# A change to a kernel

A Trainium2 kernel in Tile for eight cores. Each change is traced through the code before it is run; then its result is given, and at the end why.

## The inputs

From the reference program:

~~~python
kernel_name = 'mk_seq_postln_d1_jaxref_r8_a663a2'
~~~

The reference program's inputs, by name, type and shape, before any split over the cores:

~~~text
L0_attn_x: bfloat16 [1, 2048, 256]
L0_attn_Wq: bfloat16 [256, 256]
L0_attn_Wkv_down: bfloat16 [256, 64]
L0_attn_Wk_up: bfloat16 [64, 256]
L0_attn_Wv_up: bfloat16 [64, 256]
L0_ffn_gate_w: bfloat16 [16, 256]
L0_ffn_w1: bfloat16 [16, 176, 256]
L0_ffn_w2: bfloat16 [16, 256, 176]
L0_ffn_w3: bfloat16 [16, 176, 256]
L0_ffn_sw1: bfloat16 [352, 256]
L0_ffn_sw2: bfloat16 [256, 352]
L0_ffn_sw3: bfloat16 [352, 256]
~~~

## The kernel

This version passes the check below.

~~~python
import numpy as np
import ml_dtypes
import concourse.bass as bass
import concourse.tile as tile
from concourse import mybir
BF = mybir.dt.bfloat16
F32 = mybir.dt.float32
FR = mybir.dt.float32r
U32 = mybir.dt.uint32
ACT = mybir.ActivationFunctionType
ALU = mybir.AluOpType
ALL = [list(range(8))]
AXES = ("core_a", "core_b", "hbm")
SHIFT = 80.0
def input_shard_spec():
    return {
        "L0_attn_Wq": (None, AXES),
        "L0_attn_Wk_up": (None, AXES),
        "L0_attn_Wv_up": (None, AXES),
        "L0_ffn_w1": (AXES, None, None),
        "L0_ffn_w2": (AXES, None, None),
        "L0_ffn_w3": (AXES, None, None),
        "L0_ffn_sw1": (AXES, None),
        "L0_ffn_sw2": (None, AXES),
        "L0_ffn_sw3": (AXES, None),
    }
def _rope_table():
    freqs = 1.0 / 10000.0 ** (np.arange(0, 12, 2, dtype=np.float32) / 12)
    emb = np.arange(2048, dtype=np.float32)[:, None] * freqs[None, :].astype(np.float32)
    c, s = np.cos(emb), np.sin(emb)
    t = np.zeros((2048, 32), np.float32)
    t[:, :4] = 1.0
    t[:, 4:16:2] = c
    t[:, 5:16:2] = c
    t[:, 18:24] = -s
    t[:, 26:32] = s
    return np.ascontiguousarray(t.reshape(16, 128, 32).transpose(1, 0, 2))
def _selectors():
    e = np.zeros((3, 8, 128), np.int64)
    for r in range(8):
        e[0, r], e[1, r] = r, 8 + r
        e[2, r, 0:48], e[2, r, 48:96], e[2, r, 96:128] = r, 8 + r, 16
    e = e.reshape(-1)
    return (e[None, :] == np.arange(17)[:, None]).astype(ml_dtypes.bfloat16)
def kernel(tc, ins, outs):
    nc = tc.nc
    x = ins["L0_attn_x"]
    out = outs[0].rearrange("b s d -> (b s) d")
    xf = x.rearrange("b s d -> (b s) d")
    rope_d = nc.inline_tensor(_rope_table(), name="ropetab")
    sel_d = nc.inline_tensor(_selectors(), name="seltab")
    g_dram = [nc.dram_tensor(f"g_dram{i}", [16, n], BF) for i, n in enumerate((128, 64))]
    with (
        tc.sbuf_pool(name="const", bufs=1) as cp,
        tc.sbuf_pool(name="work", bufs=2) as wp,
        tc.sbuf_pool(name="pbuf", bufs=8) as ppool,
        tc.psum_pool(name="ps_s", bufs=3) as ps_s,
        tc.psum_pool(name="ps_o", bufs=2) as ps_o,
        tc.psum_pool(name="ps_m", bufs=2) as ps_m,
        tc.psum_pool(name="ps_y", bufs=1) as ps_y,
        tc.manual_schedule(engines={mybir.EngineType.PE, mybir.EngineType.Activation, mybir.EngineType.SP, mybir.EngineType.Pool, mybir.EngineType.DVE}),
    ):
        xT = cp.tile([128, 2, 2048], BF, name="xT")
        wd = cp.tile([128, 2, 64], BF, name="wd")
        nc.sync.dma_start(out=wd[:], in_=ins["L0_attn_Wkv_down"].rearrange("(h p) l -> p h l", p=128))
        wu = cp.tile([64, 64], BF, name="wu")
        nc.sync.dma_start(out=wu[:, 0:32], in_=ins["L0_attn_Wk_up"][:, :])
        nc.sync.dma_start(out=wu[:, 32:64], in_=ins["L0_attn_Wv_up"][:, :])
        wall = cp.tile([128, 2, 96], BF, name="wall")
        wlo = cp.tile([128, 2, 64], BF, name="wlo")
        nc.sync.dma_start_transpose(out=xT[:, :, 0:512], in_=xf[0:512, :])
        nc.scalar.dma_start(out=wall[:, :, 0:32], in_=ins["L0_attn_Wq"].rearrange("(h p) c -> p h c", p=128))
        rope = cp.tile([128, 16, 32], F32, name="rope")
        nc.sync.dma_start(out=rope[:, 0:4, :], in_=rope_d[:, 0:4, :])
        nc.sync.dma_start_transpose(out=xT[:, :, 512:1024], in_=xf[512:1024, :])
        nc.sync.dma_start(out=rope[:, 4:16, :], in_=rope_d[:, 4:16, :])
        for j in (2, 3):
            nc.sync.dma_start_transpose(out=xT[:, :, 512 * j:512 * j + 512], in_=xf[512 * j:512 * j + 512, :])
        nat = {}
        for nm, snm in (("w1", "sw1"), ("w3", "sw3")):
            t = cp.tile([128, 3, 256], BF, name=nm + "n")
            tl = cp.tile([12, 256], BF, name=nm + "l")
            w = ins["L0_ffn_" + nm]
            sh = ins["L0_ffn_" + snm]
            nc.sync.dma_start(out=t[:, 0:2, :], in_=w[:, 0:128, :].rearrange("e p d -> p e d"))
            nc.sync.dma_start(out=t[0:48, 2, :], in_=w[0, 128:176, :])
            nc.sync.dma_start(out=t[48:96, 2, :], in_=w[1, 128:176, :])
            nc.sync.dma_start(out=t[96:128, 2, :], in_=sh[0:32, :])
            nc.sync.dma_start(out=tl[:], in_=sh[32:44, :])
            nat[nm] = (t, tl)
        w2n = cp.tile([128, 2, 396], BF, name="w2n")
        for h in range(2):
            src = ins["L0_ffn_w2"][:, 128 * h:128 * h + 128, :].rearrange("e p i -> p e i")
            nc.sync.dma_start(out=w2n[:, h, 0:256].rearrange("p (e i) -> p e i", e=2), in_=src[:, :, 0:128])
            nc.sync.dma_start(out=w2n[:, h, 256:352].rearrange("p (e i) -> p e i", e=2), in_=src[:, :, 128:176])
        nc.sync.dma_start(out=w2n[:, :, 352:396], in_=ins["L0_ffn_sw2"].rearrange("(h p) i -> p h i", p=128))
        gw = cp.tile([16, 256], BF, name="gw")
        nc.sync.dma_start(out=gw[:], in_=ins["L0_ffn_gate_w"][:, :])
        pid = nc.sync.partition_id()
        xo = [cp.tile([n, 256], BF, name=f"xo{i}") for i, n in enumerate((128, 64, 64))]
        for t, (t0, n) in zip(xo, ((0, 128), (1024, 64), (1536, 64))):
            v = xf[t0:t0 + 8 * n, :].rearrange("(r p) d -> r p d", r=8)
            nc.sync.dma_start(out=t[:], in_=v[bass.ds(pid, 1)].rearrange("o p d -> (o p) d"))
        sel = cp.tile([17, 3072], BF, name="sel")
        nc.sync.dma_start(out=sel[:], in_=sel_d[:, :])
        idb = cp.tile([128, 128], BF, name="idb")
        idf = cp.tile([128, 128], F32, name="idf")
        nc.gpsimd.memset(idb[:], 1.0)
        nc.gpsimd.affine_select(idb[:], idb[:], pattern=[[-1, 128]], compare_op=ALU.is_equal, fill=0.0, base=0, channel_multiplier=1)
        qk = cp.tile([128, 16, 4, 64], BF, name="qk")
        nc.gpsimd.memset(qk[:, :, :, 48:64], 0.0)
        nc.gpsimd.memset(qk[:, :, 0:2, 48:49], -SHIFT)
        nc.gpsimd.memset(qk[:, :, 2:4, 48:50], 1.0)
        va = cp.tile([128, 16, 98], FR, name="va")
        vz = cp.tile([128, 49], F32, name="vz")
        nc.gpsimd.memset(vz[:], 0.0)
        nc.gpsimd.memset(vz[:, 16:17], 1.0)
        for h in range(2):
            nc.gpsimd.tensor_copy(va[:, :, 49 * h + 16:49 * h + 49], vz[:, 16:49].unsqueeze(1).broadcast_to([128, 16, 33]))
        nc.gpsimd.tensor_copy(idf[:], idb[:])
        iota = cp.tile([128, 16], F32, name="iota")
        nc.gpsimd.iota(iota[:], pattern=[[1, 16]], base=0, channel_multiplier=0, allow_small_or_imprecise_dtypes=True)
        mhalf = cp.tile([128, 1], F32, name="mhalf")
        nc.gpsimd.memset(mhalf[:], -0.5)
        gt = cp.tile([17, 64], BF, name="gt")
        gb = [cp.tile([128, 3, 8, n], BF, name=f"gb{i}") for i, n in enumerate((128, 64))]
        for i in range(2):
            nc.gpsimd.memset(gb[i][96:128, 2], 0.5)
        def fold_weights():
            pd = ps_m.tile([64, 256], BF, name="pd", tag="m")
            for h in range(2):
                nc.tensor.transpose(pd[:, 128 * h:128 * h + 128], wd[:, h, :], idb[:])
            wdT = cp.tile([64, 256], BF, name="wdT")
            nc.vector.tensor_copy(wdT[:], pd[:])
            pf = ps_m.tile([128, 2, 64], F32, name="pf", tag="m")
            for h in range(2):
                nc.tensor.matmul(pf[:, h, :], wdT[:, 128 * h:128 * h + 128], wu[:], start=True, stop=True)
            nc.vector.tensor_copy(wall[:, :, 32:96], pf[:])
            nc.vector.tensor_tensor(wlo[:], pf[:], wall[:, :, 32:96], ALU.subtract)
        pending = []
        def flush():
            todo = pending[:]
            pending.clear()
            for fn in todo:
                fn()
        qT = cp.tile([128, 2048], BF, name="qT")
        kT = cp.tile([128, 2048], BF, name="kT")
        def qkv(j):
            js = slice(4 * j, 4 * j + 4)
            pq = ps_m.tile([128, 4, 96], F32, name="pq", tag="m")
            for i in range(4):
                for h in range(2):
                    xt = xT[:, h, 512 * j + 128 * i:512 * j + 128 * i + 128]
                    nc.tensor.matmul(pq[:, i, :], xt, wall[:, h, :], start=h == 0, stop=False)
                    nc.tensor.matmul(pq[:, i, 32:96], xt, wlo[:, h, :], start=False, stop=h == 1)
            nc.scalar.copy(va[:, js, :].rearrange("p t (h c) -> p t h c", h=2)[:, :, :, 0:16], pq[:, :, 64:96].rearrange("p t (h c) -> p t h c", h=2))
            pending.append(lambda: rotate(j, pq))
        def rotate(j, pq):
            js = slice(4 * j, 4 * j + 4)
            src = pq[:, :, 0:64].rearrange("p t (h c) -> p t h c", h=4)
            a = wp.tile([128, 4, 4, 16], F32, name="ra")
            b = wp.tile([128, 4, 4, 16], F32, name="rb")
            tab = rope[:, js, :].unsqueeze(2)
            nc.vector.tensor_tensor(a[:], src, tab[:, :, :, 0:16].broadcast_to([128, 4, 4, 16]), ALU.mult)
            nc.vector.tensor_tensor(b[:, :, :, 0::2], src[:, :, :, 1::2], tab[:, :, :, 16:24].broadcast_to([128, 4, 4, 8]), ALU.mult)
            nc.vector.tensor_tensor(b[:, :, :, 1::2], src[:, :, :, 0::2], tab[:, :, :, 24:32].broadcast_to([128, 4, 4, 8]), ALU.mult)
            nc.vector.tensor_tensor(a[:], a[:], b[:], ALU.add)
            nc.vector.tensor_copy(qk[:, js, :, 0:16], a[:])
            nc.vector.tensor_tensor(qk[:, js, 0:2, 16:32], a[:, :, 0:2, :], qk[:, js, 0:2, 0:16], ALU.subtract)
            nc.vector.tensor_tensor(qk[:, js, 2:4, 32:48], a[:, :, 2:4, :], qk[:, js, 2:4, 0:16], ALU.subtract)
            dup = nc.scalar.copy if j == 0 else nc.vector.tensor_copy
            dup(qk[:, js, 0:2, 32:48], qk[:, js, 0:2, 0:16])
            dup(qk[:, js, 2:4, 16:32], qk[:, js, 2:4, 0:16])
        def qk_turn(j):
            pr = ps_m.tile([128, 2, 512], BF, name="pr", tag="m")
            for s in (1, 0):
                for i in range(4):
                    nc.tensor.transpose(pr[:, s, 128 * i:128 * i + 128], qk[:, 4 * j + i, 2 * s:2 * s + 2].rearrange("p h c -> p (h c)"), idb[:])
            def evac():
                nc.vector.tensor_copy(kT[:, 512 * j:512 * j + 512], pr[:, 1, :])
                (nc.scalar.copy if j == 0 else nc.vector.tensor_copy)(qT[:, 512 * j:512 * j + 512], pr[:, 0, :])
            pending.append(evac)
        o_send = [cp.tile([n, 8, 34], F32, name=f"o_send{i}") for i, n in enumerate((128, 64, 64))]
        o_recv = [cp.tile([n, 8, 34], F32, name=f"o_recv{i}") for i, n in enumerate((128, 64, 64))]
        class Block:
            def __init__(self, j):
                self.j = j
                self.groups = [[(4 * j + 1, 0, 384, 128), (4 * j + 3, 384, 128, 384)], [(4 * j + 2, 0, 256, 256)]]
                self.groups += [[(kb, 0, 512, 0)] for kb in range(4 * j, -1, -1)]
                self.count = [0, 0]
                self.total = 2 * (4 * j + 4)
                self.po = None
            def scores(self, g):
                j = self.j
                width = sum(s[2] for s in g)
                s_ps = [ps_s.tile([128, 512], F32, name="s_ps", tag="s") for _ in range(2)]
                for kb, off, w, qo in g:
                    for h in range(2):
                        nc.tensor.matmul(
                            s_ps[h][:, off:off + w],
                            kT[64 * h:64 * h + 50, 128 * kb:128 * kb + 128],
                            qT[64 * h:64 * h + 50, 512 * j + qo:512 * j + 512],
                            start=True, stop=True, tile_position=(64 * h, 0),
                        )
                ps = []
                for h in range(2):
                    p_sb = ppool.tile([128, 512], FR, name="p_sb", tag="p")
                    nc.scalar.activation(p_sb[:, 0:width], s_ps[h][:, 0:width], ACT.Exp, scale=0.25)
                    for kb, off, w, qo in g:
                        if kb >= 4 * j:
                            seg = p_sb[:, off:off + 128]
                            nc.gpsimd.affine_select(seg, seg, pattern=[[1, 128]], compare_op=ALU.is_ge, fill=0.0, base=0, channel_multiplier=-1)
                    ps.append(p_sb)
                return ps
            def values(self, g, ps):
                if self.po is None:
                    self.po = [ps_o.tile([49, 512], F32, name="po", tag="o") for _ in range(2)]
                for kb, off, w, qo in g:
                    for h in range(2):
                        for z in range(2):
                            nc.tensor.matmul(
                                self.po[z][:, qo:512],
                                va[64 * z:64 * z + 64, kb, 17 * h:17 * h + 49],
                                ps[h][64 * z:64 * z + 64, off:off + w],
                                start=self.count[z] == 0, stop=self.count[z] == self.total - 1,
                                tile_position=(64 * z, 0), skip_group_check=True,
                            )
                            self.count[z] += 1
            def evacuate(self):
                self.oa = wp.tile([49, 512], F32, name="oa")
                ob = wp.tile([49, 512], F32, name="ob")
                nc.scalar.copy(self.oa[:], self.po[0][:])
                nc.vector.tensor_copy(ob[:], self.po[1][:])
                self.ob = ob
                if self.j < 3:
                    pending.append(lambda: nc.vector.tensor_tensor(self.oa[:], self.oa[:], ob[:], ALU.add))
            def turn(self):
                j = self.j
                n = 128 if j < 2 else 64
                m = 512 // n
                ot = ps_m.tile([n, m, 64], F32, name="ot", tag="m")
                for i in range(m):
                    if j < 3:
                        nc.tensor.transpose(ot[:, i, 0:49], self.oa[:, n * i:n * i + n], idf[0:49, 0:49])
                    else:
                        for k, t in enumerate((self.oa, self.ob)):
                            nc.tensor.matmul(ot[:, i, 0:49], t[:, n * i:n * i + n], idf[0:49, 0:49], start=k == 0, stop=k == 1)
                dst = o_send[max(j - 1, 0)][:, (4 * j if j < 2 else 0):(4 * j + 4 if j < 2 else 8), :].rearrange("p s (h c) -> p s h c", h=2)
                src = ot[:].rearrange("p s (h c) -> p s h c", h=2)[:, :, :, 0:17]
                pending.append(lambda: nc.vector.tensor_copy(dst, src))
        def exchange(i):
            with tc.collective(replica_groups=ALL, shared_outs=[o_recv[i][:]], sems=1) as cc:
                (recv,) = cc.sems
                inc = cc.remote_dma_broadcast_einops(o_recv[i][:], o_send[i][:], remote_sem=recv, rearrange="R p S f -> S p R f")
                cc.wait_inc(recv, inc, acquire=[o_recv[i][:]])
        s13 = cp.tile([128, 2, 2, 396], BF, name="s13")
        s2 = cp.tile([128, 3, 256], BF, name="s2")
        s2l = cp.tile([12, 256], BF, name="s2l")
        w13 = cp.tile([128, 8, 2, 2, 396], BF, name="w13")
        w2T = cp.tile([128, 8, 3, 256], BF, name="w2T")
        w2L = cp.tile([96, 256], BF, name="w2L")
        gT = cp.tile([128, 2, 16], BF, name="gT")
        w13L = cp.tile([128, 2, 2, 8, 12], BF, name="w13L")
        def turn_w13(k):
            t, tl = nat[("w1", "w3")[k]]
            pw = ps_m.tile([128, 2, 512], BF, name="pw", tag="m")
            for h in range(2):
                for c in range(3):
                    nc.tensor.transpose(pw[:, h, 128 * c:128 * c + 128], t[:, c, 128 * h:128 * h + 128], idb[:])
                nc.tensor.transpose(pw[:, h, 384:396], tl[:, 128 * h:128 * h + 128], idb[0:12, 0:12])
            pending.append(lambda: nc.vector.tensor_copy(s13[:, k], pw[:, :, 0:396]))
        def turn_w2():
            pw = ps_m.tile([128, 4, 256], BF, name="pw2", tag="m")
            for h in range(2):
                for c in range(3):
                    nc.tensor.transpose(pw[:, c, 128 * h:128 * h + 128], w2n[:, h, 128 * c:128 * c + 128], idb[:])
                nc.tensor.transpose(pw[0:12, 3, 128 * h:128 * h + 128], w2n[:, h, 384:396], idb[:])
            pending.append(lambda: nc.vector.tensor_copy(s2[:], pw[:, 0:3, :]))
            pending.append(lambda: nc.vector.tensor_copy(s2l[:], pw[0:12, 3, :]))
        def gather_w2():
            pg = ps_m.tile([128, 2, 16], BF, name="pg", tag="m")
            for h in range(2):
                nc.tensor.transpose(pg[:, h, :], gw[:, 128 * h:128 * h + 128], idb[0:16, 0:16])
            nc.vector.tensor_copy(gT[:], pg[:])
            with tc.collective(replica_groups=ALL, shared_outs=[w2T[:], w2L[:]], sems=1) as cc:
                (recv,) = cc.sems
                inc = cc.remote_dma_broadcast_einops(w2T[:].rearrange("p r c d -> p r (c d)"), s2[:].rearrange("p c d -> p (c d)"), remote_sem=recv, repeat="R p f -> S p R f")
                inc += cc.remote_dma_broadcast_einops(w2L[:], s2l[:], remote_sem=recv, repeat="R p f -> S (R p) f")
                cc.wait_inc(recv, inc, acquire=[w2T[:], w2L[:]])
        def gather_w13():
            with tc.collective(replica_groups=ALL, shared_outs=[w13[:]], sems=1) as cc:
                (recv,) = cc.sems
                inc = cc.remote_dma_broadcast_einops(w13[:].rearrange("p r a h c -> p r (a h c)"), s13[:].rearrange("p a h c -> p (a h c)"), remote_sem=recv, repeat="R p f -> S p R f")
                cc.wait_inc(recv, inc, acquire=[w13[:]])
        def leftover_w13():
            nc.gpsimd.tensor_copy(w13L[:], w13[:, :, :, :, 384:396].rearrange("p r k h c -> p k h r c"))
        def layernorm(dst, src, n, later=False):
            st = wp.tile([128, 6], F32, name="st")
            nc.vector.bn_stats(st[0:n], src)
            mv = wp.tile([128, 2], F32, name="mv")
            nc.vector.bn_aggr(mv[0:n], st[0:n])
            ve = wp.tile([128, 1], F32, name="ve")
            nc.vector.tensor_scalar(ve[0:n], mv[0:n, 1:2], 1e-5, None, ALU.add)
            rs = wp.tile([128, 1], F32, name="rs")
            nc.gpsimd.tensor_tensor(rs[0:n], ve[0:n], mhalf[0:n], ALU.pow)
            fin = lambda: nc.vector.tensor_scalar(dst, src, mv[0:n, 0:1], rs[0:n], ALU.subtract, ALU.mult)
            pending.append(fin) if later else fin()
        def w13c(k, c, h):
            return w13[:, c % 8, k, h, 128 * (c // 8):128 * (c // 8) + 128] if c < 24 else w13L[:, k, h].rearrange("p r c -> p (r c)")
        class Piece:
            def __init__(self, i):
                self.i, self.n = i, (128, 64, 64)[i]
                n = self.n
                self.base = (0, 1024, 1536)[i]
                self.x1 = cp.tile([n, 256], F32, name=f"x1_{i}")
                self.xh = cp.tile([128, 2, n], BF, name=f"xh_{i}")
                self.hT = cp.tile([128, 25, n], BF, name=f"hT_{i}")
                self.fs = cp.tile([n, 256], BF, name=f"fs_{i}")
                self.fr = cp.tile([n, 8, 256], BF, name=f"fr_{i}")
                self.y = None
            def norm(self):
                n, i = self.n, self.i
                o = o_recv[i][:].rearrange("p r (h c) -> p r h c", h=2)
                rl = wp.tile([n, 8, 2, 1], F32, name=f"rl{i}", bufs=1)
                nc.vector.reciprocal(rl[:], o[:, :, :, 16:17])
                xr = wp.tile([n, 256], F32, name=f"xr{i}", bufs=1)
                nc.vector.tensor_tensor(xr[:].rearrange("p (r h c) -> p r h c", r=8, h=2), o[:, :, :, 0:16], rl[:].broadcast_to([n, 8, 2, 16]), ALU.mult)
                nc.vector.tensor_tensor(xr[:], xr[:], xo[i][:], ALU.add)
                layernorm(self.x1[:], xr[:], n, True)
            def turn(self):
                n = self.n
                px = ps_m.tile([128, 2, 128], F32, name="px", tag="m")
                for h in range(2):
                    nc.tensor.transpose(px[:, h, 0:n], self.x1[:, 128 * h:128 * h + 128], idf[0:n, 0:n])
                self.xl = wp.tile([128, 2, n], BF, name=f"xl{self.i}", bufs=1)
                def evac():
                    nc.vector.tensor_copy(self.xh[:], px[:, :, 0:n])
                    nc.vector.tensor_tensor(self.xl[:], px[:, :, 0:n], self.xh[:], ALU.subtract)
                pending.append(evac)
            def gate(self):
                n, i = self.n, self.i
                pl = ps_m.tile([n, 16], F32, name="pl", tag="m")
                k = 0
                for t in (self.xh, self.xl):
                    for h in range(2):
                        nc.tensor.matmul(pl[:], t[:, h, :], gT[:, h, :], start=k == 0, stop=k == 3)
                        k += 1
                pending.append(lambda: self.pick(pl))
            def pick(self, pl):
                n, i = self.n, self.i
                lg = wp.tile([n, 16], F32, name=f"lg{i}", bufs=1)
                nc.vector.tensor_copy(lg[:], pl[:])
                m8 = wp.tile([n, 8], F32, name=f"m8{i}", bufs=1)
                i8 = wp.tile([n, 8], U32, name=f"i8{i}", bufs=1)
                nc.vector.max(m8[:], lg[:])
                nm = wp.tile([n, 1], F32, name=f"nm{i}", bufs=1)
                nc.vector.tensor_scalar(nm[:], m8[:, 0:1], -1.0, None, ALU.mult)
                nc.vector.max_index(i8[:], m8[:], lg[:])
                self.eg = wp.tile([n, 16], F32, name=f"eg{i}", bufs=1)
                self.se = wp.tile([n, 1], F32, name=f"se{i}", bufs=1)
                fi = wp.tile([n, 2], F32, name=f"fi{i}", bufs=1)
                nc.vector.tensor_copy(fi[:], i8[:, 0:2])
                self.mk = wp.tile([n, 16], F32, name=f"mk{i}", bufs=1)
                nc.vector.tensor_scalar(self.mk[:], iota[0:n], fi[:, 0:1], None, ALU.is_equal)
                nc.vector.scalar_tensor_tensor(self.mk[:], iota[0:n], fi[:, 1:2], self.mk[:], ALU.is_equal, ALU.add)
                self.lg, self.nm = lg, nm
            def gate_exp(self):
                n, i = self.n, self.i
                nc.scalar.activation(self.eg[:], self.lg[:], ACT.Exp, bias=self.nm[:], accum_out=self.se[:])
                pending.append(self.gates)
            def gates(self):
                n, i = self.n, self.i
                re = wp.tile([n, 1], F32, name=f"re{i}", bufs=1)
                nc.vector.reciprocal(re[:], self.se[:])
                nc.vector.tensor_scalar(self.mk[:], self.mk[:], re[:], 0.5, ALU.mult, ALU.mult)
                self.g = wp.tile([n, 17], BF, name=f"g{i}", bufs=1)
                nc.vector.memset(self.g[:, 16:17], 0.5)
                nc.vector.tensor_tensor(self.g[:, 0:16].rearrange("p (w r) -> p r w", w=2), self.eg[:].rearrange("p (r w) -> p r w", w=2), self.mk[:].rearrange("p (r w) -> p r w", w=2), ALU.mult)
            def gate_turn(self):
                n, i = self.n, self.i
                pgt = ps_m.tile([17, n], BF, name="pgt", tag="m")
                nc.tensor.transpose(pgt[:], self.g[:], idb[0:n, 0:n])
                pending.append(lambda: nc.vector.tensor_copy(gt[:], pgt[:]) if i == 2 else self.spread(pgt))
            def spread(self, pgt):
                n, i = self.n, self.i
                gs = wp.tile([16, n], BF, name=f"gs{i}", bufs=1)
                nc.vector.tensor_copy(gs[:], pgt[0:16, :])
                nc.sync.dma_start(out=g_dram[i][:, :], in_=gs[:])
                gd = g_dram[i][:, :].rearrange("(w r) t -> w r t", w=2)
                nc.sync.dma_start(out=gb[i][:, 0:2], in_=gd.unsqueeze(0).broadcast_to([128, 2, 8, n]))
                for w in range(2):
                    nc.sync.dma_start(out=gb[i][48 * w:48 * w + 48, 2], in_=gd[w].unsqueeze(0).broadcast_to([48, 8, n]))
            def spread_pe(self, z):
                n = self.n
                pg = ps_m.tile([128, 8, n], F32, name="pgb", tag="m")
                for c in range(8):
                    nc.tensor.matmul(pg[:, c, :], sel[:, 128 * (8 * z + c):128 * (8 * z + c) + 128], gt[:], start=True, stop=True)
                hT = self.hT[:, 8 * z:8 * z + 8, :]
                pending.append(lambda: nc.vector.tensor_tensor(hT, hT, pg[:], ALU.mult))
            def up(self, cs, tail):
                n, i = self.n, self.i
                per = (512 if tail else 256) // n
                m = 96 if cs[0] == 24 else 128
                nn = len(cs)
                if tail:
                    u1 = ps_s.tile([128, per, n], F32, name="u1", tag="s")[0:m, 0:nn]
                    u3 = ps_o.tile([128, per, n], F32, name="u3", tag="o")[0:m, 0:nn]
                else:
                    u = ps_m.tile([128, 2, per, n], F32, name="u", tag="m")
                    u1, u3 = u[0:m, 0, 0:nn], u[0:m, 1, 0:nn]
                for k, u in ((0, u1), (1, u3)):
                    for c in cs:
                        for h in range(2):
                            nc.tensor.matmul(u[:, c - cs[0], :], w13c(k, c, h), self.xh[:, h, :], start=h == 0, stop=h == 1)
                hT = self.hT[0:m, cs[0]:cs[0] + nn, :]
                th = wp.tile([128, per, n], BF, name=f"th{tail}{i}", bufs=2)[0:m, 0:nn]
                nc.scalar.activation(th, u1, ACT.Tanh, scale=0.5)
                if tail:
                    t3 = wp.tile([128, per, n], BF, name=f"t3{i}", bufs=2)[0:m, 0:nn]
                    nc.scalar.copy(t3, u3)
                    u3 = t3
                uu = wp.tile([128, per, n], BF, name=f"uu{tail}{i}", bufs=2)[0:m, 0:nn]
                def combine():
                    nc.vector.scalar_tensor_tensor(uu, th, 1.0, u1, ALU.add, ALU.mult)
                    if m == 96:
                        nc.vector.scalar_tensor_tensor(hT, uu, 0.5, u3, ALU.mult, ALU.mult)
                    else:
                        nc.vector.tensor_tensor(hT, uu, u3, ALU.mult)
                pending.append(combine)
            def weigh(self, z):
                sl = slice(8 * z, 8 * z + 8)
                g = gb[self.i][:, z]
                hT = self.hT[:, sl, :]
                (nc.gpsimd if self.i == 0 else nc.vector).tensor_tensor(hT, hT, g, ALU.mult)
            def down(self, z):
                n, i = self.n, self.i
                last_c = 23
                self.first = self.y is None
                if self.y is None:
                    shape = [128, 256] if n == 128 else [128, 2, n]
                    self.y = ps_y.tile(shape, F32, name="y", tag="y")
                for c in (range(8 * z, 8 * z + 8) if z < 3 else [24]):
                    hT = self.hT[:, c, :] if c < 24 else self.hT[0:96, c, :]
                    self.first = self.first and c == 24
                    w2 = w2T[:, c % 8, c // 8, :] if c < 24 else w2L[:]
                    if n == 128:
                        nc.tensor.matmul(self.y[:], hT, w2, start=self.first, stop=c == last_c)
                    else:
                        for h in range(2):
                            nc.tensor.matmul(self.y[:, h, :], w2[:, 128 * h:128 * h + 128], hT, start=self.first and h == 0, stop=c == last_c and h == 1, skip_group_check=True)
            def close(self):
                n, i = self.n, self.i
                y = self.y
                if n == 64:
                    ys = wp.tile([128, 2, n], F32, name=f"ys{i}", bufs=1)
                    nc.scalar.copy(ys[:], y[:])
                    y = ps_m.tile([n, 256], F32, name="yt", tag="m")
                    for h in range(2):
                        nc.tensor.transpose(y[:, 128 * h:128 * h + 128], ys[:, h, :], idf[:])
                x2 = wp.tile([n, 256], F32, name=f"x2{i}", bufs=1)
                nc.vector.tensor_tensor(x2[:], self.x1[:], y[:], ALU.add)
                layernorm(self.fs[:], x2[:], n)
            def publish(self):
                n, i = self.n, self.i
                with tc.collective(replica_groups=ALL, shared_outs=[self.fr[:]], sems=1) as cc:
                    (recv,) = cc.sems
                    inc = cc.remote_dma_broadcast_einops(self.fr[:], self.fs[:], remote_sem=recv, repeat="R p f -> S p R f")
                    cc.wait_inc(recv, inc, acquire=[self.fr[:]])
                nc.sync.dma_start(out=out[self.base:self.base + 8 * n, :].rearrange("(r p) d -> p r d", r=8), in_=self.fr[:])
        P = [Piece(i) for i in range(3)]
        blocks = [Block(j) for j in range(4)]
        steps = [(bl, g) for bl in blocks for g in bl.groups]
        last = {}
        for n, (bl, g) in enumerate(steps):
            last[bl.j] = n
        chain, bulk = [], []
        def add(step, fn, *a):
            chain.append((step, fn, a))
        def add_chain(p, step, gap):
            add(step, p.turn)
            add(step + 1, p.gate)
            add(step + 1 + gap, p.gate_exp)
            add(step + 2 + 2 * gap, p.gate_turn)
        def hand_over(i):
            blocks[i + 1].turn()
            exchange(i)
            P[i].norm()
        add(0, turn_w13, 0)
        add(0, qk_turn, 1)
        add(1, turn_w13, 1)
        add(2, turn_w2)
        add(3, qkv, 2)
        add(3, gather_w13)
        add(3, blocks[0].turn)
        add(6, qk_turn, 2)
        add(8, qkv, 3)
        add(last[1] + 2, blocks[1].turn)
        add(last[1] + 2, exchange, 0)
        add(last[1] + 2, qk_turn, 3)
        add(last[1] + 3, gather_w2)
        add(last[1] + 5, P[0].norm)
        add(last[1] + 9, P[0].turn)
        add(last[1] + 10, P[0].gate)
        add(last[1] + 12, P[0].gate_exp)
        add(last[1] + 13, leftover_w13)
        add(last[1] + 14, P[0].gate_turn)
        add(last[2] + 2, blocks[2].turn)
        add(last[2] + 2, exchange, 1)
        add(last[2] + 6, P[1].norm)
        add(last[2] + 9, P[1].turn)
        add(last[2] + 10, P[1].gate)
        add(last[2] + 12, P[1].gate_exp)
        add(last[2] + 14, P[1].gate_turn)
        early = 6
        for b in range(early):
            bulk.append((last[1] + 11, P[0].up, ([2 * b, 2 * b + 1], False)))
        def pop(step, k):
            for _ in range(k):
                flush()
                for q in (chain, bulk)[0:2 if step % 2 == 0 else 1]:
                    if q and q[0][0] <= step:
                        _, fn, a = q.pop(0)
                        fn(*a)
                        break
        def do(fn, *a):
            flush()
            fn(*a)
        fold_weights()
        do(qkv, 0)
        do(qkv, 1)
        rot1 = pending.pop()
        do(qk_turn, 0)
        flush()
        pending.append(rot1)
        LOOK = 2
        ready = {}
        for n in range(LOOK):
            ready[n] = steps[n][0].scores(steps[n][1])
        for n, (bl, g) in enumerate(steps):
            if n + LOOK < len(steps):
                pop(n, 1)
                ready[n + LOOK] = steps[n + LOOK][0].scores(steps[n + LOOK][1])
            pop(n, 1 if n < 3 else 0)
            bl.values(g, ready.pop(n))
            if n == last[bl.j]:
                bl.evacuate()
        flush()
        print("LEFT", len(chain), len(bulk))
        while chain or bulk:
            pop(10 ** 6, 1)
        o, q, p = P
        rest = list(range(2 * early, 24))
        ups = [rest[k:k + 4] for k in range(0, len(rest), 4)]
        do(o.up, ups[0], True)
        do(blocks[3].turn)
        do(exchange, 2)
        for cs in ups[1:]:
            do(o.up, cs, True)
        do(o.up, [24], True)
        for z in range(3):
            do(o.weigh, z)
        do(q.up, list(range(0, 8)), True)
        do(p.norm)
        do(q.up, list(range(8, 16)), True)
        do(o.down, 3)
        do(o.down, 0)
        do(q.up, list(range(16, 24)), True)
        do(p.turn)
        do(o.down, 1)
        do(p.gate)
        do(q.up, [24], True)
        do(p.up, list(range(0, 8)), True)
        do(p.gate_exp)
        do(o.down, 2)
        do(o.close)
        do(p.up, list(range(8, 16)), True)
        do(p.gate_turn)
        for z in range(3):
            do(q.weigh, z)
        do(p.up, list(range(16, 24)), True)
        do(q.down, 3)
        for z in range(3):
            do(q.down, z)
        do(p.up, [24], True)
        do(p.spread_pe, 0)
        do(q.close)
        do(p.spread_pe, 1)
        do(p.spread_pe, 2)
        do(p.down, 3)
        for z in range(3):
            do(p.down, z)
        do(o.publish)
        do(q.publish)
        do(p.close)
        p.publish()
~~~

## The check

Each version is built for the chip and then run in the instruction-level simulator with its race detector on. The run must end, and the outputs must be finite and agree with the reference within bounds. A version can fail by a data race, a semaphore race, a deadlock, NaN or inf, wrong values, a read of memory that it has not written, or a refusal by the build. The simulator fills memory that was never written with NaN and refuses most reads of bytes that still belong to an earlier tile. Tile gives a tile its slot at its first write; tiles of one tag take their slots in the order in which the code first writes them, while other ready work may be reordered; a deadlock over slots is found when the kernel is built.

## Change 1, to the kernel above

~~~diff
--- before.py
+++ after.py
@@ -64,8 +64,8 @@
         wd = cp.tile([128, 2, 64], BF, name="wd")
         nc.sync.dma_start(out=wd[:], in_=ins["L0_attn_Wkv_down"].rearrange("(h p) l -> p h l", p=128))
         wu = cp.tile([64, 64], BF, name="wu")
-        nc.sync.dma_start(out=wu[:, 0:32], in_=ins["L0_attn_Wk_up"][:, :])
-        nc.sync.dma_start(out=wu[:, 32:64], in_=ins["L0_attn_Wv_up"][:, :])
+        nc.scalar.dma_start(out=wu[:, 0:32], in_=ins["L0_attn_Wk_up"][:, :])
+        nc.scalar.dma_start(out=wu[:, 32:64], in_=ins["L0_attn_Wv_up"][:, :])
         wall = cp.tile([128, 2, 96], BF, name="wall")
         wlo = cp.tile([128, 2, 64], BF, name="wlo")
         nc.sync.dma_start_transpose(out=xT[:, :, 0:512], in_=xf[0:512, :])
@@ -126,15 +126,24 @@
         gb = [cp.tile([128, 3, 8, n], BF, name=f"gb{i}") for i, n in enumerate((128, 64))]
         for i in range(2):
             nc.gpsimd.memset(gb[i][96:128, 2], 0.5)
+        wz = cp.tile([128, 512], BF, name="wz")
+        nc.vector.memset(wz[:], 0.0)
+        def warm(count, cols=512):
+            wps = ps_y.tile([128, 512], F32, name="wps", tag="y")
+            for _ in range(count):
+                nc.tensor.matmul(wps[:, 0:cols], wz[:, 0:128], wz[:, 0:cols], start=True, stop=True)
         def fold_weights():
+            warm(5)
             pd = ps_m.tile([64, 256], BF, name="pd", tag="m")
             for h in range(2):
                 nc.tensor.transpose(pd[:, 128 * h:128 * h + 128], wd[:, h, :], idb[:])
+            warm(3)
             wdT = cp.tile([64, 256], BF, name="wdT")
             nc.vector.tensor_copy(wdT[:], pd[:])
             pf = ps_m.tile([128, 2, 64], F32, name="pf", tag="m")
             for h in range(2):
                 nc.tensor.matmul(pf[:, h, :], wdT[:, 128 * h:128 * h + 128], wu[:], start=True, stop=True)
+            warm(2)
             nc.vector.tensor_copy(wall[:, :, 32:96], pf[:])
             nc.vector.tensor_tensor(wlo[:], pf[:], wall[:, :, 32:96], ALU.subtract)
         pending = []
@@ -206,10 +215,9 @@
                 for h in range(2):
                     p_sb = ppool.tile([128, 512], FR, name="p_sb", tag="p")
                     nc.scalar.activation(p_sb[:, 0:width], s_ps[h][:, 0:width], ACT.Exp, scale=0.25)
-                    for kb, off, w, qo in g:
-                        if kb >= 4 * j:
-                            seg = p_sb[:, off:off + 128]
-                            nc.gpsimd.affine_select(seg, seg, pattern=[[1, 128]], compare_op=ALU.is_ge, fill=0.0, base=0, channel_multiplier=-1)
+                    if g[0][0] >= 4 * j:
+                        seg = p_sb[:].rearrange("p (s c) -> p s c", c=128)[:, 0:4:3, :] if len(g) == 2 else p_sb[:, 0:128].unsqueeze(1)
+                        nc.gpsimd.affine_select(seg, seg, pattern=[[0, len(g)], [1, 128]], compare_op=ALU.is_ge, fill=0.0, base=0, channel_multiplier=-1)
                     ps.append(p_sb)
                 return ps
             def values(self, g, ps):
@@ -529,10 +537,12 @@
         do(qkv, 0)
         do(qkv, 1)
         rot1 = pending.pop()
+        warm(5, 256)
         do(qk_turn, 0)
+        warm(4, 256)
         flush()
         pending.append(rot1)
-        LOOK = 2
+        LOOK = 3
         ready = {}
         for n in range(LOOK):
             ready[n] = steps[n][0].scores(steps[n][1])
~~~

### Trace

1. The diff, hunk by hunk.
   - The two `wu` loads move from `nc.sync` to `nc.scalar`. Same bytes, `wu[:, 0:32]` and `wu[:, 32:64]`.
   - A new SBUF tile `wz` [128, 512] bf16 (1 KiB a partition) is memset on VectorE. New `warm` writes `wps` [128, 512] F32 in `ps_y`, tag "y", one slot. Calls of 5, 3 and 2 go into `fold_weights`.
   - The causal mask becomes one `affine_select` over one or two 128-column segments of `p_sb`, tag "p".
   - `warm(5, 256)` and `warm(4, 256)` go around `do(qk_turn, 0)`. `LOOK` goes from 2 to 3, which touches tags "s" and "p" and moves the reads of `kT`/`qT`.

2. Do the moved loads lose an ordering? `wu` has one reader, the matmul `pf[:, h, :]`, and Tile tracks that dependency whichever queue issues the DMA. The Trainium skill's page on DMA says SP and ACT both issue plain HWDGE copies, so the engine is legal. The matmul waits on both completions, and nothing depends on the order of the two.

3. Is `warm` legal? PSUM banks are 3 + 2 + 2 + 1 = 8, and `wps` is 512 × 4 = 2048 bytes, one bank, sharing the existing `ps_y` slot.
   - The stationary operand `wz[:, 0:128]` and moving `wz[:, 0:512]` are bf16 with K = 128; `wz` is fully memset earlier in the code.
   - Each matmul has `start=True, stop=True`. The Trainium skill's PSUM page says such a first matmul clears the written bits of its bank and overwrites, so repeating it accumulates nothing.
   - The calls allocate `wps` five times on one slot. All writers are on PE, no other engine reads it, and the calls come before the first `self.y`. No later allocation must precede an earlier one, so there is no slot cycle.
   - `self.y` starts with chunk 24: `self.first and c == 24` for z = 3, which comes first for each piece, so stale bits from `wps` are cleared there.

4. Does the merged mask cover the same columns? For the pair group, the offsets are 0 and 384. Viewed as four segments of 128, `0:4:3` selects segments 0 and 3, hence columns 0 and 384.
   - The pattern `[[0, 2], [1, 128]]` gives the condition column − partition ≥ 0 in each, as before.
   - For a single group, `unsqueeze(1)` gives [128, 1, 128] with pattern `[[0, 1], [1, 128]]`.
   - The test `g[0][0] >= 4 * j` is true for kb = 4j+1, 4j+2 and 4j, and false for smaller kb. Operands are SBUF, so Pool may access them. The mask is equivalent.

5. Do eight "p" slots suffice at `LOOK = 3`? Before `values(n)` the code holds groups n to n+3: 4 × 2 = 8 tiles. The next pair, group n+4, comes after `values(n)` has been issued, which frees two. Exactly eight fit. For tag "s", three slots serve pairs whose exp is issued right after the pair's matmuls; the seventh tile waits only on an earlier exp. Neither makes a cycle.

6. Are `kT` and `qT` ready when the deeper lookahead reads them? Block j has 2 + 4j + 1 groups: 3, 7, 11, 15. Steps 0–2 are block 0, 3–9 block 1, 10–20 block 2, 21–35 block 3.
   Before the loop, `qkv(0)` and `qkv(1)` have run, `rot1` was held aside, and `qk_turn(0)` plus the following `flush()` have written `kT[:, 0:512]` and `qT[:, 0:512]`. Then `rot1` is appended again. Preloading scores 0, 1, 2 uses only block 0, so those reads are covered.

7. First trip, n = 0. `n + LOOK < len(steps)` is 3 < 36, so `pop(0, 1)` runs. Its `flush()` executes `rotate(1)`, which writes `qk`. Then the first chain entry is taken: `add(0, turn_w13, 0)`, ahead of `add(0, qk_turn, 1)`. The inner `break` stops at one item.
   Next, `ready[3]` calls `blocks[1].scores` on its first group, `(5, 0, 384, 128), (7, 384, 128, 384)`. The matmuls read `kT[..., 640:768]` and `kT[..., 896:1024]`, and `qT[..., 640:1024]` and `qT[..., 896:1024]`.

8. Who wrote those columns? Only `evac` of `qk_turn(1)` writes `kT[:, 512:1024]` and `qT[:, 512:1024]`.
   - `qk_turn(1)` is popped by the second call at n = 0, `pop(n, 1 if n < 3 else 0)`, which follows the scores of step 3.
   - Its `evac` waits in `pending` until the flush at n = 1.
   - With `LOOK = 2` the call at n = 0 was step 2, in block 0, and step 3 came at n = 1 after that flush. The deeper lookahead removed exactly that margin.
   Tile sees the later write as one that must follow the read; it cannot invent the missing producer. The tile exists already, through block 0's write, but these columns are blank.

9. Do later block boundaries also break? Block 2's step 10 is scored at n = 7; `qk_turn(2)` pops at n = 6 and is flushed at the start of n = 7, in time. Block 3's step 21 is scored at n = 18; `qk_turn(3)` pops at n = 13 and is flushed at n = 14. Only the block 1 boundary fails.

10. Ranking. The early read at step 3 occurs in the code's own order, hence on every schedule. The PE reads NaN-filled columns of `kT` and `qT`. The forecast is a read of never-written memory met first, with NaN downstream as the alternative report. Warm-up, mask and DMA changes show no fault.

Verdict before the run: it reads memory that it has not written, or goes out of bounds (chance of passing: 3 in 100).

### Result

The version read memory that it had not written, or went out of bounds.

~~~text
concourse.bass_interp.WorkerFailure: Worker process crashed during simulation: 1 (exit code 1), 2 (exit code 1), 3 (exit code 1), 4 (exit code 1), 5 (exit code 1), 6 (exit code 1), 7 (exit code 1), 8 (exit code 1)
Worker 1 raised RuntimeError: Attempt to read data for sbuf tensor kT_192 (id: 34) accessed memory that's uninitialized
(The other workers' errors are in this exception's `raised`, and on stderr.)
~~~

## Trying a fix

Step 8 found this: `kT_192` is `kT`, whose columns 640:768 and 896:1024 step 3 reads at n = 0. A repair must flush `rotate(1)`, issue `qk_turn(1)` and flush its `evac` before that call. The chain head and first `pop` can do this and keep `LOOK = 3`.

~~~diff
--- before.py
+++ after.py
@@ -494,6 +494,6 @@
             exchange(i)
             P[i].norm()
+        add(0, qk_turn, 1)
         add(0, turn_w13, 0)
-        add(0, qk_turn, 1)
         add(1, turn_w13, 1)
         add(2, turn_w2)
@@ -549,5 +549,5 @@
         for n, (bl, g) in enumerate(steps):
             if n + LOOK < len(steps):
-                pop(n, 1)
+                pop(n, 2 if n == 0 else 1)
                 ready[n + LOOK] = steps[n + LOOK][0].scores(steps[n + LOOK][1])
             pop(n, 1 if n < 3 else 0)
~~~

At n = 0 the first round flushes `rotate(1)` and issues `qk_turn(1)`; the second flushes its `evac`, then issues `turn_w13(0)`. Only then come the scores of step 3. The two `m` slots are free by then, since `pr` follows `evac` of block 0 and `pw` follows `rotate(1)`. From n = 1 the chain pops as before. The remaining risk is a second fault that the stop hid, in the warm-up or the merged mask. Chance of passing: 90 in 100.

The patched version passed the check.

The run confirms that producing block 1's columns before step 3 is scored suffices in this check; the patched version was not run on a chip. The patch cures the fault and keeps every hunk of change 1. It gives up issuing `turn_w13(0)` ahead of `qk_turn(1)`, and step 3's scores now wait in PE order behind both. Another place would be just before the main loop: flush `rotate(1)`, issue `qk_turn(1)`, flush again, and drop its chain entry (not run). No run tested the swap and the extra pop apart.

## Why change 1 failed

The rule comes from the message and the code: a plain matmul's read of columns that nothing has yet written is refused, and Tile orders conflicting accesses as the code issues them, so a write issued later cannot serve an earlier read. In the original kernel `LOOK = 2` scored step 3 at n = 1, after the flush that runs the deferred `evac`. A chip would read stale SBUF as keys and queries, giving wrong attention (not run).

The trace in hindsight. The forecast was right, and for the real cause. Steps 7 and 8 decided it, and they hold. Recounted: groups 3, 7, 11, 15 total 36; the slices for kb 5 and 7; four groups of two "p" tiles make eight; `qk_turn(2)` taken at n = 6 and `qk_turn(3)` at n = 13. The result confirms the unwritten read of `kT`, so NaN downstream was not the first report. The message itself settles nothing about the warm-up, merged mask or moved loads; the patched version leaves them in place, so they pass this check there.

To carry over. When a software-pipelined loop's lookahead grows, recheck at each block boundary that the producer, including any deferred closure that does its final write, is issued before the earlier consumer.
